# A change to a kernel

A Trainium2 kernel in Tile for eight cores. Each change is traced through the code before it is run; then its result is given, and at the end why.

## The inputs

From the reference program:

~~~python
kernel_name = 'mk_decoder_postln_d1_seqx_r8_6158b8'
~~~

The reference program's inputs, by name, type and shape, before any split over the cores:

~~~text
x: bfloat16 [32, 64, 128]
ctx_1024: bfloat16 [32, 64, 128]
L0_attn_in_proj_w: bfloat16 [384, 128]
L0_attn_in_proj_b: bfloat16 [384]
L0_attn_out_proj_w: bfloat16 [128, 128]
L0_attn_out_proj_b: bfloat16 [128]
L0_xattn_Wq: bfloat16 [128, 128]
L0_xattn_bq: bfloat16 [128]
L0_xattn_Wk: bfloat16 [128, 128]
L0_xattn_bk: bfloat16 [128]
L0_xattn_Wv: bfloat16 [128, 128]
L0_xattn_bv: bfloat16 [128]
L0_xattn_Wo: bfloat16 [128, 128]
L0_xattn_bo: bfloat16 [128]
L0_ffn_sW1: bfloat16 [1, 128, 512]
L0_ffn_sb1: bfloat16 [1, 512]
L0_ffn_sW2: bfloat16 [1, 512, 128]
L0_ffn_sb2: bfloat16 [1, 128]
L0_ffn_rW1: bfloat16 [15, 128, 256]
L0_ffn_rb1: bfloat16 [15, 256]
L0_ffn_rW2: bfloat16 [15, 256, 128]
L0_ffn_rb2: bfloat16 [15, 128]
L0_ffn_gW: bfloat16 [128, 15]
L0_ffn_gb: bfloat16 [15]
~~~

## The kernel

This version passes the check below.

~~~python
from concourse import mybir
import numpy as np
import ml_dtypes
AF = mybir.ActivationFunctionType
ALU = mybir.AluOpType
AX = mybir.AxisListType
BF = mybir.dt.bfloat16
F32 = mybir.dt.float32
EPS = 1e-5
def input_shard_spec():
    ax = ("core_a", "core_b", "hbm")
    return {"x": (None, ax, None), "ctx_1024": (ax, None, None)}
def _consts():
    p = np.arange(128)
    ident = np.eye(128)
    maskq = ((p[:, None] % 32) // 8 == np.arange(4)[None, :]).astype(np.float64)
    sel = np.zeros((128, 8, 32))
    for g in range(4):
        for b in range(8):
            sel[32 * g + b, b, :] = -1.0
    res = np.eye(128)
    res[0:127, 127] = -1.0
    res[127, :] = 0.0
    parts = [maskq, -ident, sel.reshape(128, 256), res, 2.0 * res]
    return np.concatenate(parts, axis=1).astype(ml_dtypes.bfloat16)
def kernel(tc, ins, outs):
    with tc.manual_schedule():
        _body(tc, ins, outs)
def _body(tc, ins, outs):
    nc = tc.nc
    out = outs[0]
    V, A, G, SP = nc.vector, nc.scalar, nc.gpsimd, nc.sync
    def mm(o, l, r, start=True, stop=True, tp=None):
        return nc.tensor.matmul(o, lhsT=l, rhs=r, start=start, stop=stop, skip_group_check=True, tile_position=tp)
    T = nc.tensor.transpose
    cd = nc.inline_tensor(_consts(), name="kconsts")
    with tc.sbuf_pool(name="sb", bufs=1) as pool, tc.psum_pool(name="ps", bufs=1) as pp:
        def sb(name, shape, dt=BF):
            return pool.tile(shape, dt, name=name)
        def ps(name, shape, bank, dt=F32):
            return pp.tile(shape, dt, name=name, offset=2048 * bank)
        xs = [sb(f"xs{t}", [128, 128]) for t in range(2)]
        xv = ins["x"].rearrange("s (t b) e -> t b s e", t=2)
        ct = sb("ct", [128, 644])
        ws = sb("ws", [128, 2, 128])
        wv = sb("wv", [128, 128])
        bz = sb("bz", [128, 640])
        cs = sb("cs", [128, 2, 128])
        wos = sb("wos", [128, 128])
        wx = sb("wx", [128, 2, 128])
        NW = 512 + 3840
        W = sb("W", [128, NW + 144])
        Wb = sb("Wb", [128, NW + 144])
        bxt = sb("bxt", [128, 4, 32])
        wop = sb("wop", [128, 2, 8, 128])
        vxb = sb("vxb", [128, 2, 16, 2, 32])
        res = sb("res", [128, 2, 128])
        rb2 = sb("rb2", [15, 128])
        w2s = sb("w2s", [128, 4, 128])
        w2r = sb("w2r", [128, 15, 2, 128])
        G.dma_start(out=xs[1][:], in_=xv[1])
        V.memset(bz[:].bitcast(F32), 0.0)
        G.dma_start(out=bz[0:1, 0:384], in_=ins["L0_attn_in_proj_b"][:].unsqueeze(0))
        ident = sb("ident", [128, 128])[:]
        G.memset(ident, 0.0)
        G.affine_select(out=ident, in_=ident, compare_op=ALU.not_equal, fill=1.0, base=0, pattern=[[-1, 128]],
                        channel_multiplier=1)
        wsv = ins["L0_attn_in_proj_w"].rearrange("(k p) i -> p k i", p=128)
        SP.dma_start(out=ws[:, 0:2], in_=wsv[:, 0:2])
        SP.dma_start(out=xs[0][:], in_=xv[0])
        SP.dma_start(out=ct[:], in_=cd[:, 0:644])
        A.preload_act_table_set("natural_log_exp_and_others")
        SP.dma_start(out=wv[:], in_=wsv[:, 2])
        SP.dma_start(out=cs[:], in_=ins["ctx_1024"].rearrange("n t e -> (n t) e").rearrange("(t p) e -> p t e", p=128))
        SP.dma_start(out=wos[:], in_=ins["L0_attn_out_proj_w"][:, :])
        for i, k in ((1, "v"), (0, "k")):
            SP.dma_start(out=wx[:, i, :], in_=ins["L0_xattn_W" + k][:, :])
        SP.dma_start(out=W[0:127, NW + 16:NW + 144], in_=ins["L0_xattn_Wq"][0:127, :])
        SP.dma_start(out=Wb[0:127, NW + 16:NW + 144], in_=ins["L0_xattn_Wq"][127:128, :].to_broadcast([127, 128]))
        SP.dma_start(out=W[0:127, 0:512], in_=ins["L0_ffn_sW1"][0, 0:127, :])
        SP.dma_start(out=Wb[0:127, 0:512], in_=ins["L0_ffn_sW1"][0, 127:128, :].to_broadcast([127, 512]))
        def load_w1(e0, e1):
            c = slice(512 + 256 * e0, 512 + 256 * e1)
            n = e1 - e0
            SP.dma_start(out=W[0:127, c].rearrange("d (e f) -> d e f", e=n),
                         in_=ins["L0_ffn_rW1"][e0:e1, 0:127, :].rearrange("e d f -> d e f"))
            SP.dma_start(out=Wb[0:127, c].rearrange("d (e f) -> d e f", e=n),
                         in_=ins["L0_ffn_rW1"][e0:e1, 127:128, :].rearrange("e d f -> d e f").to_broadcast([127, n, 256]))
        load_w1(0, 7)
        load_w1(7, 15)
        SP.dma_start(out=W[0:127, NW:NW + 15], in_=ins["L0_ffn_gW"][0:127, :])
        SP.dma_start(out=Wb[0:127, NW:NW + 15], in_=ins["L0_ffn_gW"][127:128, :].to_broadcast([127, 15]))
        ones = sb("ones", [128, 256])
        V.memset(ones[:], 1.0)
        V.memset(bxt[:].rearrange("p j d -> p (j d)").bitcast(F32), 0.0)
        epst = sb("epst", [128, 1], F32)
        V.memset(epst[:], EPS)
        mhalf = sb("mhalf", [128, 1], F32)
        V.memset(mhalf[:], -0.5)
        nm = sb("nm", [128, 4, 32])
        V.memset(nm[:], 0.0)
        vXf = sb("vX", [128, 1152])
        vX = vXf[:].rearrange("p (a q h b c) -> p a q h b c", a=2, q=4, h=4, b=4)
        V.memset(vXf[:].bitcast(F32), 0.0)
        yc1 = sb("yc1", [128, 2, 128])
        dr1 = [sb(f"dr1{t}", [128, 128]) for t in range(2)]
        x1s = sb("x1s", [128, 256])
        V.memset(x1s[96:128, :], 1.0)
        x2T = [sb(f"x2T{p}", [128, 128]) for p in range(2)]
        for p in range(2):
            V.memset(x2T[p][96:128, :], 1.0)
        G.dma_start(out=bz[0:1, 512:640], in_=ins["L0_xattn_bv"][:].unsqueeze(0))
        G.dma_start(out=bxt[0:16, :, 0:8], in_=ins["L0_xattn_bk"].rearrange("(c d) -> c d", d=8).unsqueeze(1).to_broadcast([16, 4, 8]))
        G.dma_start(out=bz[0:1, 384:512], in_=ins["L0_attn_out_proj_b"][:].unsqueeze(0))
        G.dma_start(out=W[127:128, NW + 16:NW + 144], in_=ins["L0_xattn_bq"][:].unsqueeze(0))
        G.dma_start(out=Wb[127:128, NW + 16:NW + 144], in_=cd[127:128, 388:516])
        wqp = sb("wqp", [128, 16, 32])
        G.memset(wqp[:].rearrange("p c d -> p (c d)").bitcast(F32), 0.0)
        for b4 in range(4):
            V.memset(vX[32 * b4:32 * b4 + 32, :, :, :, b4, 8:9].rearrange("p a q h c -> p (a q h) c"), 1.0)
        def late_loads():
            G.dma_start(out=res[0:127], in_=cd[0:127, 388:644].rearrange("p (a c) -> p a c", a=2))
            G.dma_start(out=res[127:128, 0, :], in_=ins["L0_xattn_bo"][:].unsqueeze(0))
            G.dma_start(out=res[127:128, 1, :], in_=ins["L0_ffn_sb2"][:, :])
            G.memset(wop[:].rearrange("p n c d -> p (n c d)").bitcast(F32), 0.0)
            wo2 = ins["L0_xattn_Wo"].rearrange("(g c d) e -> g d c e", g=2, c=8)
            for g in range(2):
                for n2 in range(2):
                    r = 64 * g + 32 * n2
                    G.dma_start(out=wop[r:r + 8, n2, :, :], in_=wo2[g])
        def late_loads2():
            G.dma_start(out=W[127:128, NW:NW + 15], in_=ins["L0_ffn_gb"][:].unsqueeze(0))
            G.dma_start(out=W[127:128, 0:512], in_=ins["L0_ffn_sb1"][:, :])
            G.dma_start(out=W[127:128, 512:NW], in_=ins["L0_ffn_rb1"].rearrange("e f -> (e f)").unsqueeze(0))
            G.dma_start(out=rb2[:], in_=ins["L0_ffn_rb2"][:, :])
        late_loads()
        def warm(cols, bank):
            wt = ps(f"warm{len(warms)}", [128, 512], bank)
            warms.append(wt)
            for c in range(cols, 0, -512):
                c = min(c, 512)
                mm(wt[:, 0:c], ident, ct[:, 0:c])
        warms = []
        def fold(a, b):
            V.tensor_tensor(W[0:127, a:b], W[0:127, a:b], Wb[0:127, a:b], ALU.subtract)
        maskq = ct[:, 0:4]
        negi = ct[:, 4:132]
        sel = ct[:, 132:388]
        xT = sb("xT", [128, 256])
        pwT = ps("pwT", [128, 2, 128], 5, BF)
        for k in range(2):
            T(pwT[:, k, :], ws[:, k, :], ident)
        for t in (0, 1):
            pxT = ps(f"pxT{t}", [128, 128], 4 if t == 0 else 2, BF)
            T(pxT[:], xs[t][:], ident)
            V.tensor_copy(xT[:, 128 * t:128 * t + 128], pxT[:])
        pQ = [ps(f"pQ{k}", [128, 256], 6 - 3 * k) for k in range(2)]
        maskf = sb("maskf", [128, 4], F32)
        V.tensor_copy(maskf[:], maskq)
        wT = sb("wT", [128, 3, 128])
        A.copy(wT[:, 0:2], pwT[:])
        pK = ps("pK", [128, 256], 7)
        pV = ps("pV", [128, 2, 128], 4)
        for t_, c in ((pQ[0], 0), (pQ[1], 0), (pK, 1)):
            mm(t_[:], wT[:, c, :], xT[:], stop=(c == 1))
            if c == 0:
                mm(t_[:], bz[:, 0:128], ones[:], start=False)
        pwV = ps("pwV", [128, 128], 5, BF)
        T(pwV[:], wv[:], ident)
        kT = sb("kT", [128, 8, 32])
        qbd = sb("qbd", [128, 8, 4, 32])
        pQv = [t_[:].rearrange("p (b s) -> p b s", b=8) for t_ in pQ]
        qv = V.tensor_tensor(qbd[:, :, 0:2].rearrange("p b h s -> p h b s"),
                             pQv[0].unsqueeze(1).to_broadcast([128, 2, 8, 32]),
                             maskq[:, 0:2].unsqueeze(2).unsqueeze(3).to_broadcast([128, 2, 8, 32]), ALU.mult)
        for h in (2, 3):
            qa = A.activation(qbd[:, :, h], pQv[1], AF.Copy, scale=maskf[:, h:h + 1])
            tc.declare_no_dep(qa.ins, qv.ins, reason="disjoint heads")
        V.tensor_copy(kT[:].rearrange("p b s -> p (b s)"), pK[:])
        V.tensor_copy(wT[:, 2], pwV[:])
        S1a = ps("S1a", [128, 4, 512], 0)
        for hq in range(4):
            r = slice(32 * hq, 32 * hq + 32)
            for b in range(8):
                mm(S1a[:, hq, 32 * b:32 * b + 32], qbd[r, b].rearrange("p h s -> p (h s)"), kT[r, b, :], tp=(32 * hq, 0))
        for bh in range(2):
            mm(pV[:, bh, :], ones[:, 0:128], bz[:, 256:384], start=(bh == 0), stop=False)
            mm(pV[:, bh, :], xT[:, 128 * bh:128 * bh + 128], wT[:, 2, :], start=False)
        cT = sb("cT", [128, 256])
        nmT = sb("nmT", [128, 128])
        wop_perm = sb("wosp", [128, 4, 4, 8])
        pT = sb("pT", [128, 4, 256])
        S1b = S1a[:, :, 256:512]
        red, ex1 = [], []
        V.tensor_copy(wop_perm[:], wos[:].rearrange("o (hq h d) -> o h hq d", hq=4, h=4))
        def half_mm(a, *args, **kw):
            m_ = mm(*args, **kw)
            for o in (red[1:] if a == 0 else ex1):
                tc.declare_no_dep(m_.ins, o.ins, reason="other banks")
        for a in range(2):
            red.append(V.tensor_reduce(nm[:, 2 * a:2 * a + 2, 0:8],
                            S1a[:, 2 * a:2 * a + 2, 0:256].rearrange("p q (b k) -> p q b k", k=32), AX.X, ALU.max))
        for b4 in range(4):
            r = slice(32 * b4, 32 * b4 + 32)
            A.copy(vX[r, :, :, :, b4, 0:8].rearrange("p a q h d -> p (a q h) d"), pV[r].rearrange("p a (g d) -> p (a g) d", d=8))
        pnT = [ps(f"pnT{a}", [128, 128], 5 + a, BF) for a in range(2)]
        def s1b(a):
            for hq in (2 * a, 2 * a + 1):
                r = slice(32 * hq, 32 * hq + 32)
                for bh in range(2):
                    for b4 in range(4):
                        b = 4 * bh + b4
                        half_mm(a, S1b[32 * b4:32 * b4 + 32, hq, 128 * bh:128 * bh + 128], kT[r, b, :],
                                qbd[r, b].rearrange("p h s -> p (h s)"), start=(bh == 0), stop=False, tp=(32 * hq, 32 * b4))
        def shift1(a):
            for hq in (2 * a, 2 * a + 1):
                r = slice(32 * hq, 32 * hq + 32)
                for bh in range(2):
                    half_mm(a, S1b[:, hq, 128 * bh:128 * bh + 128], sel[r, 128 * bh:128 * bh + 128], nmT[r, :],
                            start=False, tp=(32 * hq, 0))
        T(pnT[0][0:64, :], nm[:, 0:2].rearrange("p q b -> p (q b)"), ident)
        V.tensor_copy(nmT[0:64, :], pnT[0][0:64, :])
        s1b(0)
        T(pnT[1][:], nm[:].rearrange("p q b -> p (q b)"), ident)
        V.tensor_copy(nmT[64:128, :], pnT[1][64:128, :])
        shift1(0)
        ex1.append(A.activation(pT[:, 0:2, :], S1a[:, 0:2, 256:512], AF.Exp, scale=8.0 ** -0.5))
        s1b(1)
        shift1(1)
        ex1.append(A.activation(pT[:, 2:4, :], S1a[:, 2:4, 256:512], AF.Exp, scale=8.0 ** -0.5))
        pcT = ps("pcT", [128, 256], 7, BF)
        for t in range(2):
            T(pcT[:, 128 * t:128 * t + 128], cs[:, t, :], ident)
        V.tensor_copy(cT[:], pcT[:])
        poW = ps("poW", [128, 128], 4, BF)
        T(poW[:], wop_perm[:].rearrange("o h q d -> o (h q d)"), ident)
        owT = sb("owT", [128, 128])
        V.tensor_copy(owT[:], poW[:])
        V.memset(vxb[:, 0].rearrange("p h n d -> p (h n d)"), 0.0)
        V.tensor_tensor(wqp[:, :, 0:8], W[:, NW + 16:NW + 144].rearrange("e (c d) -> e c d", d=8),
                        Wb[:, NW + 16:NW + 144].rearrange("e (c d) -> e c d", d=8), ALU.subtract)
        A1 = ps("A1", [128, 2, 4, 4, 9], 5)
        pKx = ps("pKx", [128, 16, 64], 6)
        def kbias(k):
            mm(pKx[:, 8 * k:8 * k + 8, :], bxt[:].rearrange("c j d -> c (j d)"),
               ident[:, 8 * k:8 * k + 8].unsqueeze(2).to_broadcast([128, 8, 64]), stop=False)
        pVr = ps("pVr", [128, 2, 128], 4)
        for a in range(2):
            for hq in (2 * a, 2 * a + 1):
                for bh in range(2):
                    for h in range(4):
                        mm(A1[32 * h:32 * h + 32, bh, hq], pT[:, hq, 128 * bh + 32 * h:128 * bh + 32 * h + 32],
                           vX[:, bh, hq, h], tp=(0, 32 * h))
        for p in range(2):
            mm(pVr[:, p, :], cT[:, 128 * p:128 * p + 128], wx[:, 1, :], start=(p == 0), stop=False)
            mm(pVr[:, p, :], ones[:, 0:128], bz[:, 512:640], start=False)
        vr = sb("vr", [128, 2, 128])
        A.copy(vr[:], pVr[:])
        vd = nc.dram_tensor("vscratch", [256, 128], BF)
        SP.dma_start(out=vd[:, :].rearrange("(p t) e -> t p e", p=2), in_=vr[:])
        vd4 = vd[:, :].rearrange("(p n h r) (c d) -> p n r c h d", p=2, n=2, h=16, c=16)
        def vxb_load(p, eng):
            for n2 in range(2):
                for r4 in range(4):
                    eng.dma_start(out=vxb[64 * n2 + r4:64 * n2 + 64:4, p, :, n2, 0:8], in_=vd4[p, n2, r4])
        vxb_load(0, SP)
        SP.dma_start(out=w2s[:], in_=ins["L0_ffn_sW2"][0].rearrange("(p k) d -> p k d", k=4))
        for e in range(0, 15, 3):
            SP.dma_start(out=w2r[:, e:e + 3], in_=ins["L0_ffn_rW2"][e:e + 3].rearrange("e (p j) d -> p e j d", j=2))
        pY = [ps(f"pY{t}", [128, 128], t) for t in range(2)]
        for t in range(2):
            mm(pY[t][:], xT[:, 128 * t:128 * t + 128], ident, stop=False)
            mm(pY[t][:], ones[:, 0:128], bz[:, 384:512], start=False, stop=False)
        kbias(0)
        rc = sb("rc", [128, 2, 4, 4], F32)
        V.reciprocal(rc[:], A1[:, :, :, :, 8])
        om = sb("om", [128, 2, 4, 4, 8])
        oT = sb("oT", [128, 2, 128])
        for t in range(2):
            V.tensor_tensor(om[:, t].rearrange("p b q d -> p q b d"), A1[:, t, :, :, 0:8],
                            rc[:, t].unsqueeze(3).to_broadcast([128, 4, 4, 8]), ALU.mult)
        for t in range(2):
            V.transpose(oT[:, t, :], om[:, t].rearrange("p b q d -> p (b q d)"))
            mm(pY[t][:], oT[:, t, :], owT[:], start=False)
        def heads8(pt, wsrc, src, m=8, cr=range(16)):
            for c in cr:
                for j in range(4):
                    mm(pt[32 * j:32 * j + m, c, :], wsrc[:, m * c:m * c + m], src(j),
                       start=(m == 32 and c % 8 == 0), tp=(0, 32 * j))
        cTv = cT[:].rearrange("e (n hh j r) -> e n hh j r", n=4, hh=4, j=4)
        csrc = lambda j: cTv[:, :, :, j, :].rearrange("e n hh r -> e (n hh) r")
        kbias(1)
        heads8(pKx, wx[:, 0], csrc)
        warm(512, 4)
        st = sb("l1s", [128, 2, 6], F32)
        mv = sb("l1m", [128, 2, 2], F32)
        rs = sb("l1r", [128, 2], F32)
        for t in range(2):
            V.bn_stats(st[:, t, :], pY[t][:])
        for t in range(2):
            V.bn_aggr(mv[:, t, :], st[:, t, :])
        A.activation(rs[:], mv[:, :, 1], AF.Ln, bias=epst[:])
        A.activation(rs[:], rs[:], AF.Exp, scale=-0.5)
        x1sv = x1s[:].rearrange("e (s b) -> e b s", b=8)
        px1 = [ps(f"px1{t}", [128, 128], 2 + t) for t in range(2)]
        for t in range(2):
            V.tensor_scalar(yc1[:, t, :], pY[t][:], mv[:, t, 0:1], None, ALU.subtract)
        V.tensor_scalar(dr1[0][:], ident, rs[:, 0:1], None, ALU.mult)
        V.tensor_scalar(dr1[1][:], ident, rs[:, 1:2], None, ALU.mult)
        for t in range(2):
            mm(px1[t][:], yc1[:, t, :], dr1[t][:])
            cp = A.copy if t == 0 else V.tensor_copy
            cp(x1sv[0:127, 4 * t:4 * t + 4, :], px1[t][0:127].rearrange("e (b s) -> e b s", b=4))
        x1r = sb("x1r", [128, 8, 32])
        with tc.collective(replica_groups=[list(range(8))], shared_outs=[x1r[:]], sems=1) as cc:
            cc.remote_dma_broadcast_einops(x1r[:], x1s[:], remote_sem=cc.sems[0], rearrange="R p (S c) -> S p R c")
            cc.wait_inc(cc.sems[0], 16, acquire=[x1r[:]])
        warm(1536, 4)
        def pm(t):
            return t.rearrange("p c (g r) -> p c g r", r=4)
        kx = sb("kx", [128, 16, 16, 4])
        qx = sb("qx", [128, 16, 16, 4])
        A.copy(kx[:].rearrange("p g c r -> p c g r"), pm(pKx[:]))
        V.memset(vxb[:, 1].rearrange("p h n d -> p (h n d)"), 0.0)
        fold(0, 2304)
        x1tok = sb("x1tok", [128, 4, 8, 8])
        G.tensor_copy(x1tok[:], x1r[:].rearrange("e R (n b) -> e n R b", n=4))
        vxb_load(1, G)
        late_loads2()
        x1v = x1r[:].rearrange("e (hh jl) (n jh r) -> e hh jl n jh r", jl=2, n=4, jh=2)
        pQx = ps("pQx", [128, 16, 64], 4)
        heads8(pQx, wqp[:].rearrange("e c d -> e (c d)"),
               lambda j: x1v[:, :, j // 2, :, j % 2, :].rearrange("e hh n r -> e n hh r"), m=32)
        warm(1024, 0)
        qes = []
        qd = qx[:].rearrange("p g c r -> p c g r")
        for g in range(2):
            for k, eng in ((0, A.copy), (1, V.tensor_copy if g == 0 else A.copy)):
                qe = eng(qd[:, 8 * k:8 * k + 8, 8 * g:8 * g + 8], pm(pQx[:])[:, 8 * k:8 * k + 8, 8 * g:8 * g + 8])
                for o, oe in qes:
                    if (oe == A.copy) != (eng == A.copy) and (g, k) != (1, 1):
                        tc.declare_no_dep(qe.ins, o.ins, reason="disjoint heads")
                qes.append((qe, eng))
        kxv = kx[:].rearrange("p (n hh) c r -> p n hh (c r)", n=4)
        qxv = qx[:].rearrange("p (n hh) c r -> p n hh (c r)", n=4)
        S2 = [ps(f"S2{p}", [128, 4, 512], 4 * p) for p in range(2)]
        S2v = [S2[p][:, :, 0:256].rearrange("p j (h t) -> p j h t", h=4) for p in range(2)]
        E = [sb(f"E{p}", [128, 4, 4, 64]) for p in range(2)]
        En = [sb(f"En{p}", [128, 4, 4, 64]) for p in range(2)]
        ea = {}
        mx = sb("mx", [128, 2, 64])
        rcx = sb("rcx", [128, 2, 64])
        for p in range(2):
            if p == 1:
                warm(1536, 6)
            for n2 in range(2):
                n = 2 * p + n2
                for hh in range(4):
                    for j in range(4):
                        r = slice(32 * j, 32 * j + 8)
                        mm(S2v[p][64 * n2:64 * n2 + 64, j, hh, :], kxv[r, n, hh], qxv[r, n, hh],
                           start=(hh == 0), stop=False, tp=(32 * j, 64 * n2))
        def shift_exp(p):
            for k in range(2):
                for j in (2 * k, 2 * k + 1):
                    m_ = mm(S2v[p][:, j], negi, mx[:, p, :].unsqueeze(1).to_broadcast([128, 4, 64]), start=False)
                    if k == 1:
                        tc.declare_no_dep(m_.ins, ea[p, 0].ins, reason="other banks")
                ea[p, k] = A.activation(E[p][:, 2 * k:2 * k + 2].rearrange("p j h t -> p j (h t)"),
                                        S2[p][:, 2 * k:2 * k + 2, 0:256], AF.Exp, scale=128.0 ** -0.5)
        def norm(p):
            pD = S2[p][:, 0, 256:320]
            for i in range(16):
                m_ = mm(pD, ident, E[p][:, i // 4, i % 4, :], start=(i == 0), stop=(i == 15))
                if i < 8:
                    tc.declare_no_dep(m_.ins, ea[p, 1].ins, reason="other banks, other half of E")
        def recip(p):
            pD = S2[p][:, 0, 256:320]
            with nc.allow_low_precision(reason="softmax weights are bf16"):
                V.reciprocal(rcx[:, p, :], pD)
        def en(p, k):
            h2 = slice(2 * k, 2 * k + 2)
            V.tensor_tensor(En[p][:, :, h2, :], E[p][:, :, h2, :],
                            rcx[:, p, :].unsqueeze(1).unsqueeze(1).to_broadcast([128, 4, 2, 64]), ALU.mult)
        for p in range(2):
            V.tensor_reduce(mx[:, p, :], S2v[p].rearrange("p j h t -> p t j h"), AX.XY, ALU.max)
        fold(2304, 3584)
        shift_exp(0)
        norm(0)
        recip(0)
        en(0, 0)
        en(0, 1)
        shift_exp(1)
        obx = sb("obx", [128, 2, 8, 16, 4])
        A2 = [[ps(f"A2{p}{k}", [128, 8, 32], 4 * p + 1 + k) for k in range(2)] for p in range(2)]
        py = [ps(f"py{p}", [128, 128], 4 * p + 3) for p in range(2)]
        mvs = {}
        def x2_center(p):
            V.tensor_scalar(yc2[:, p, :], py[p][:], mvs[f"l2{p}"][0][:, 0:1], None, ALU.subtract)
        def x2_diag(p):
            V.tensor_scalar(dr2[:, p, :], ident, mvs[f"l2{p}"][1][:], None, ALU.mult)
        yc2 = sb("yc2", [128, 2, 128])
        dr2 = sb("dr2", [128, 2, 128])
        def ln_stats(name, y, act=False):
            s_ = sb(name + "s", [128, 6], F32)
            m_ = sb(name + "m", [128, 2], F32)
            r_ = sb(name + "r", [128, 1], F32)
            V.bn_stats(s_[:], y)
            V.bn_aggr(m_[:], s_[:])
            if act:
                A.activation(r_[:], m_[:, 1:2], AF.Ln, bias=epst[:])
                A.activation(r_[:], r_[:], AF.Exp, scale=-0.5)
                mvs[name] = (m_, r_)
                if name == "l20":
                    A.preload_act_table_set("gelu_and_others")
                return
            G.tensor_scalar(r_[:], m_[:, 1:2], EPS, None, ALU.add)
            G.tensor_tensor(r_[:], r_[:], mhalf[:], ALU.pow)
            mvs[name] = (m_, r_)
        def x1res(p):
            mm(py[p][:], x1tok[:, 2 * p:2 * p + 2].rearrange("e n R b -> e (n R b)"), res[:, 0, :], stop=False)
        def xattn(p, k):
            for h in range(8 * k, 8 * k + 8):
                for g in range(2):
                    mm(A2[p][h // 8][64 * g:64 * g + 64, h % 8, :], vxb[:, p, h].rearrange("q n d -> q (n d)"),
                       En[p][:, h % 4, h // 4, 32 * g:32 * g + 32], tp=(0, 64 * g))
        def obx_copy(p, k, eng):
            eng(obx[:, p, :, 8 * k:8 * k + 8].rearrange("q c h r -> q h c r"),
                A2[p][k][:].rearrange("q h (c r) -> q h c r", c=8))
        def outproj(p):
            for c in range(8):
                for n2 in range(2):
                    mm(py[p][64 * n2:64 * n2 + 64, :], obx[:, p, c].rearrange("q h r -> q (h r)"), wop[:, n2, c, :],
                       start=False, tp=(0, 64 * n2))
        warm(512, 0)
        x1res(0)
        xattn(0, 0)
        xattn(0, 1)
        fold(3584, NW + 15)
        obx_copy(0, 0, A.copy)
        obx_copy(0, 1, V.tensor_copy)
        norm(1)
        outproj(0)
        recip(1)
        ln_stats("l20", py[0][:], act=True)
        en(1, 0)
        x2_center(0)
        x2_diag(0)
        en(1, 1)
        warm(1536, 0)
        x1res(1)
        xattn(1, 0)
        def x2_finish(p):
            px2 = ps(f"px2{p}", [128, 128], 4 * p)
            mm(px2[:], yc2[:, p, :], dr2[:, p, :])
            V.tensor_copy(x2T[p][0:127, :], px2[0:127, :])
        gate = sb("gate", [128, 2, 15], F32)
        gT = [sb(f"gT{p}", [15, 128]) for p in range(2)]
        pl = {}
        def logits(p):
            pl[p] = ps(f"pl{p}", [128, 15], 3 + p)
            mm(pl[p][:], x2T[p][:], W[:, NW:NW + 15])
        rt = {n: sb("rt" + n, [128, 2, k], F32) for n, k in
              (("m8", 8), ("d", 15), ("th", 15), ("msk", 15), ("den", 15), ("ex", 15), ("sm", 1))}
        gbf = sb("gbf", [128, 2, 15])
        def router(p):
            m8, d, th, msk, den, ex, sm = (rt[n][:, p, :] for n in ("m8", "d", "th", "msk", "den", "ex", "sm"))
            lg = pl[p][:]
            V.max(m8, lg)
            V.tensor_tensor(d, lg, m8[:, 0:1].to_broadcast([128, 15]), ALU.subtract)
            V.tensor_tensor(msk, lg, m8[:, 2:3].to_broadcast([128, 15]), ALU.is_ge)
            yield
            A.activation(th, d, AF.Tanh, scale=0.5)
            yield
            V.tensor_scalar(den, th, -1.0, 1.0, ALU.mult, ALU.add)
            V.reciprocal(den, den)
            yield
            V.scalar_tensor_tensor(ex, th, 1.0, den, ALU.add, ALU.mult)
            V.tensor_reduce(sm, ex, AX.X, ALU.add)
            V.tensor_tensor(ex, ex, msk, ALU.mult)
            yield
            V.reciprocal(sm, sm)
            V.tensor_tensor(gate[:, p, :], ex, sm.to_broadcast([128, 15]), ALU.mult)
            V.tensor_copy(gbf[:, p, :], gate[:, p, :])
            yield
        def gate_T(p):
            pg = ps(f"pg{p}", [128, 128], 6 - p, BF)
            T(pg[0:15, :], gbf[:, p, :], ident)
            V.tensor_copy(gT[p][:], pg[0:15, :])
        w1sv = W[:, 0:512].rearrange("d (p k) -> d k p", k=4)
        w1rv = W[:, 512:NW].rearrange("d (e p j) -> d e j p", e=15, j=2)
        units = [[("s", k) for k in range(4)]]
        units += [[("r", e, j) for e in range(2 * v, min(2 * v + 2, 15)) for j in range(2)] for v in range(8)]
        NU = len(units)
        order = [list(range(NU)), list(range(1, NU)) + [0]]
        ygroups = [(1, 2), (3, 4), (5, 6), (7, 8)]
        yidx = {v: q for q, grp in enumerate(ygroups) for v in grp}
        hbs, Ys, ygs = {}, {}, {}
        F = [None, None]
        def up(u):
            p, v = u // NU, order[u // NU][u % NU]
            unit = units[v]
            H = ps(f"H{u}", [128, 4, 128], u % 4)
            for k, ch in enumerate(unit):
                w = w1sv[:, ch[1], :] if ch[0] == "s" else w1rv[:, ch[1], ch[2], :]
                mm(H[:, k, :], w, x2T[p][:], start=(k == 0))
            hb = sb(f"hb{u}", [128, 4, 128])
            A.activation(hb[:, 0:len(unit), :], H[:, 0:len(unit), :], AF.Gelu)
            if u == 2 * NU - 1:
                A.preload_act_table_set("natural_log_exp_and_others")
            hbs[u] = hb
        def resid(p):
            F[p] = ps(f"F{p}", [128, 128], 5 - p)
            mm(F[p][:], x2T[p][:], res[:, 1, :], start=True, stop=False)
        def down(u):
            p, v = u // NU, order[u // NU][u % NU]
            unit, hb = units[v], hbs[u]
            if v == 0:
                for k in range(4):
                    mm(F[p][:], hb[:, k, :], w2s[:, k, :], start=False, stop=False)
                return
            q = yidx[v]
            grp = ygroups[q]
            e0 = 2 * (grp[0] - 1)
            if v == grp[0]:
                Ys[p, q] = ps(f"Y{p}{q}", [128, 4, 128], 6 + q % 2)
            Y = Ys[p, q]
            for k in range(0, len(unit), 2):
                e = unit[k][1]
                for j in range(2):
                    mm(Y[:, e - e0, :], hb[:, k + j, :], w2r[:, e, j, :], start=(v == grp[0] and k == 0 and j == 0), stop=False)
            if v == grp[-1]:
                ne = min(e0 + 2 * len(grp), 15) - e0
                yg = sb(f"yg{p}{q}", [128, 4, 128])
                V.tensor_tensor(yg[:, 0:ne, :], Y[:, 0:ne, :],
                                gate[:, p, e0:e0 + ne].unsqueeze(2).to_broadcast([128, ne, 128]), ALU.mult)
                while ne > 1 and (p, q) and p == 0 and q < 3:
                    h = ne // 2
                    G.tensor_tensor(yg[:, 0:h, :], yg[:, 0:h, :], yg[:, ne - h:ne, :], ALU.add)
                    ne = ne - h
                ygs[p, q] = (yg, ne)
        def acc(p, q):
            yg, ne = ygs[p, q]
            for k in range(ne):
                mm(F[p][:], ident, yg[:, k, :], start=False)
        def bias2(p):
            mm(F[p][:], gT[p][:], rb2[:], start=False)
        def stats3(p):
            ln_stats(f"l3{p}", F[p][:], act=(p == 1))
            V.tensor_scalar(yc3[p][:], F[p][:], mvs[f"l3{p}"][0][:, 0:1], None, ALU.subtract)
        pieces = [[(0, 128)], [(0, 64), (64, 128)]]
        ov = out.rearrange("(R p n) (u q) e -> p (n u) R (q e)", R=8, p=2, q=4)
        every = [[sb(f"every{p}{k}", [(b - a) // 4, 8, 512]) for k, (a, b) in enumerate(pieces[p])] for p in range(2)]
        yo = [sb(f"yo{p}", [128, 128]) for p in range(2)]
        def finish(p):
            (V if p else G).tensor_scalar(yo[p][:], yc3[p][:], mvs[f"l3{p}"][1][:], None, ALU.mult)
            with tc.collective(replica_groups=[list(range(8))], shared_outs=[t[:] for t in every[p]], sems=len(pieces[p])) as cc:
                for k, (a, b) in enumerate(pieces[p]):
                    cc.remote_dma_broadcast_einops(every[p][k][:], yo[p][a:b], remote_sem=cc.sems[k],
                                                   repeat="R (p q) f -> S p R (q f)", sizes={"q": 4})
                for k, (a, b) in enumerate(pieces[p]):
                    cc.wait_inc(cc.sems[k], 16, acquire=[every[p][k][:]])
                    SP.dma_start(out=ov[p, a // 4:b // 4], in_=every[p][k][:])
        yc3 = [sb(f"yc3{p}", [128, 128], F32) for p in range(2)]
        rg = [router(p) for p in range(2)]
        x2_finish(0)
        logits(0)
        obx_copy(1, 0, V.tensor_copy)
        next(rg[0])
        up(0)
        next(rg[0])
        up(1)
        xattn(1, 1)
        next(rg[0])
        obx_copy(1, 1, V.tensor_copy)
        up(2)
        resid(0)
        next(rg[0])
        next(rg[0])
        def stats2():
            ln_stats("l21", py[1][:])
            x2_center(1)
        extra = {0: [lambda: outproj(1), stats2], 3: [lambda: x2_finish(1)], 5: [lambda: logits(1)], 7: [lambda: resid(1), lambda: acc(0, 0)],
                 9: [lambda: acc(0, 1)], 10: [lambda: bias2(0), lambda: acc(0, 3), lambda: acc(0, 2), lambda: stats3(0)],
                 13: [lambda: finish(0)], 14: [lambda: gate_T(1)],
                 17: [lambda: acc(1, 0), lambda: acc(1, 1), lambda: bias2(1), lambda: acc(1, 2), lambda: acc(1, 3), lambda: stats3(1)]}
        for d in range(2 * NU):
            if d + 3 < 2 * NU:
                up(d + 3)
            if d == 2:
                x2_diag(1)
            if d == 8:
                gate_T(0)
            if d >= 6:
                next(rg[1], None)
            down(d)
            for f in extra.get(d, ()):
                f()
        finish(1)
~~~

## The check

Each version is built for the chip and then run in the instruction-level simulator with its race detector on. The run must end, and the outputs must be finite and agree with the reference within bounds. A version can fail by a data race, a semaphore race, a deadlock, NaN or inf, wrong values, a read of memory that it has not written, or a refusal by the build. The simulator fills memory that was never written with NaN and refuses most reads of bytes that still belong to an earlier tile. Tile gives a tile its slot at its first write; tiles of one tag take their slots in the order in which the code first writes them, while other ready work may be reordered; a deadlock over slots is found when the kernel is built.

## Change 1, to the kernel above

~~~diff
--- before.py
+++ after.py
@@ -39,8 +39,8 @@
             return pool.tile(shape, dt, name=name)
         def ps(name, shape, bank, dt=F32):
             return pp.tile(shape, dt, name=name, offset=2048 * bank)
-        xs = [sb(f"xs{t}", [128, 128]) for t in range(2)]
-        xv = ins["x"].rearrange("s (t b) e -> t b s e", t=2)
+        xs = sb("xs", [128, 2, 128])
+        xv = ins["x"].rearrange("s (t b) e -> b s t e", t=2)
         ct = sb("ct", [128, 644])
         ws = sb("ws", [128, 2, 128])
         wv = sb("wv", [128, 128])
@@ -58,16 +58,15 @@
         rb2 = sb("rb2", [15, 128])
         w2s = sb("w2s", [128, 4, 128])
         w2r = sb("w2r", [128, 15, 2, 128])
-        G.dma_start(out=xs[1][:], in_=xv[1])
+        G.dma_start(out=xs[:], in_=xv)
         V.memset(bz[:].bitcast(F32), 0.0)
-        G.dma_start(out=bz[0:1, 0:384], in_=ins["L0_attn_in_proj_b"][:].unsqueeze(0))
         ident = sb("ident", [128, 128])[:]
         G.memset(ident, 0.0)
         G.affine_select(out=ident, in_=ident, compare_op=ALU.not_equal, fill=1.0, base=0, pattern=[[-1, 128]],
                         channel_multiplier=1)
+        G.dma_start(out=bz[0:1, 0:384], in_=ins["L0_attn_in_proj_b"][:].unsqueeze(0))
         wsv = ins["L0_attn_in_proj_w"].rearrange("(k p) i -> p k i", p=128)
         SP.dma_start(out=ws[:, 0:2], in_=wsv[:, 0:2])
-        SP.dma_start(out=xs[0][:], in_=xv[0])
         SP.dma_start(out=ct[:], in_=cd[:, 0:644])
         A.preload_act_table_set("natural_log_exp_and_others")
         SP.dma_start(out=wv[:], in_=wsv[:, 2])
@@ -152,32 +151,37 @@
             T(pwT[:, k, :], ws[:, k, :], ident)
         for t in (0, 1):
             pxT = ps(f"pxT{t}", [128, 128], 4 if t == 0 else 2, BF)
-            T(pxT[:], xs[t][:], ident)
+            T(pxT[:], xs[:, t, :], ident)
             V.tensor_copy(xT[:, 128 * t:128 * t + 128], pxT[:])
         pQ = [ps(f"pQ{k}", [128, 256], 6 - 3 * k) for k in range(2)]
+        pbq = ps("pbq", [128, 1], 7)
+        mm(pbq[:], bz[:, 0:128], ones[:, 0:1])
         maskf = sb("maskf", [128, 4], F32)
         V.tensor_copy(maskf[:], maskq)
+        bq = sb("bq", [128, 1], F32)
+        V.tensor_copy(bq[:], pbq[:])
+        maskb = sb("maskb", [128, 4], F32)
+        V.tensor_scalar(maskb[:], maskf[:], bq[:], None, ALU.mult)
         wT = sb("wT", [128, 3, 128])
         A.copy(wT[:, 0:2], pwT[:])
         pK = ps("pK", [128, 256], 7)
         pV = ps("pV", [128, 2, 128], 4)
-        for t_, c in ((pQ[0], 0), (pQ[1], 0), (pK, 1)):
-            mm(t_[:], wT[:, c, :], xT[:], stop=(c == 1))
-            if c == 0:
-                mm(t_[:], bz[:, 0:128], ones[:], start=False)
+        for t_, c in ((pQ[1], 0), (pQ[0], 0), (pK, 1)):
+            mm(t_[:], wT[:, c, :], xT[:])
         pwV = ps("pwV", [128, 128], 5, BF)
         T(pwV[:], wv[:], ident)
         kT = sb("kT", [128, 8, 32])
         qbd = sb("qbd", [128, 8, 4, 32])
         pQv = [t_[:].rearrange("p (b s) -> p b s", b=8) for t_ in pQ]
-        qv = V.tensor_tensor(qbd[:, :, 0:2].rearrange("p b h s -> p h b s"),
-                             pQv[0].unsqueeze(1).to_broadcast([128, 2, 8, 32]),
-                             maskq[:, 0:2].unsqueeze(2).unsqueeze(3).to_broadcast([128, 2, 8, 32]), ALU.mult)
-        for h in (2, 3):
-            qa = A.activation(qbd[:, :, h], pQv[1], AF.Copy, scale=maskf[:, h:h + 1])
-            tc.declare_no_dep(qa.ins, qv.ins, reason="disjoint heads")
-        V.tensor_copy(kT[:].rearrange("p b s -> p (b s)"), pK[:])
+        qas = [A.activation(qbd[:, :, h], pQv[1], AF.Identity, scale=maskf[:, h:h + 1], bias=maskb[:, h:h + 1]) for h in (2, 3)]
+        qv = V.scalar_tensor_tensor(qbd[:, :, 0:2].rearrange("p b h s -> p h b s"),
+                                    pQv[0].unsqueeze(1).to_broadcast([128, 2, 8, 32]), bq[:],
+                                    maskq[:, 0:2].unsqueeze(2).unsqueeze(3).to_broadcast([128, 2, 8, 32]), ALU.add, ALU.mult)
+        for qa in qas:
+            tc.declare_no_dep(qv.ins, qa.ins, reason="disjoint heads")
+        A.copy(kT[:].rearrange("p b s -> p (b s)"), pK[:])
         V.tensor_copy(wT[:, 2], pwV[:])
+        V.memset(vxb[:, 0].rearrange("p h n d -> p (h n d)"), 0.0)
         S1a = ps("S1a", [128, 4, 512], 0)
         for hq in range(4):
             r = slice(32 * hq, 32 * hq + 32)
@@ -190,44 +194,49 @@
         nmT = sb("nmT", [128, 128])
         wop_perm = sb("wosp", [128, 4, 4, 8])
         pT = sb("pT", [128, 4, 256])
-        S1b = S1a[:, :, 256:512]
-        red, ex1 = [], []
         V.tensor_copy(wop_perm[:], wos[:].rearrange("o (hq h d) -> o h hq d", hq=4, h=4))
-        def half_mm(a, *args, **kw):
-            m_ = mm(*args, **kw)
-            for o in (red[1:] if a == 0 else ex1):
-                tc.declare_no_dep(m_.ins, o.ins, reason="other banks")
+        S1c = ps("S1c", [128, 2, 512], 5)
+        S1b = [S1c[:, :, 0:256], S1a[:, 0:2, 256:512]]
+        pnT = [ps("pnT0", [128, 128], 7, BF)[:], S1a[:, 2, 256:320].bitcast(BF)]
+        red = []
+        def s1b(a):
+            for k in range(2):
+                r = slice(64 * a + 32 * k, 64 * a + 32 * k + 32)
+                for bh in range(2):
+                    for b4 in range(4):
+                        b = 4 * bh + b4
+                        m_ = mm(S1b[a][32 * b4:32 * b4 + 32, k, 128 * bh:128 * bh + 128], kT[r, b, :],
+                                qbd[r, b].rearrange("p h s -> p (h s)"), start=(bh == 0), stop=False, tp=(64 * a + 32 * k, 32 * b4))
+                        if a:
+                            tc.declare_no_dep(m_.ins, red[1].ins, reason="other banks")
+        def shift1(a):
+            for k in range(2):
+                r = slice(64 * a + 32 * k, 64 * a + 32 * k + 32)
+                for bh in range(2):
+                    mm(S1b[a][:, k, 128 * bh:128 * bh + 128], sel[r, 128 * bh:128 * bh + 128], nmT[r, :],
+                       start=False, tp=(64 * a + 32 * k, 0))
+        def exp1(a):
+            A.activation(pT[:, 2 * a:2 * a + 2, :], S1b[a], AF.Exp, scale=8.0 ** -0.5)
+        def vx_copy(b4, eng):
+            r = slice(32 * b4, 32 * b4 + 32)
+            eng(vX[r, :, :, :, b4, 0:8].rearrange("p a q h d -> p (a q h) d"), pV[r].rearrange("p a (g d) -> p (a g) d", d=8))
         for a in range(2):
             red.append(V.tensor_reduce(nm[:, 2 * a:2 * a + 2, 0:8],
                             S1a[:, 2 * a:2 * a + 2, 0:256].rearrange("p q (b k) -> p q b k", k=32), AX.X, ALU.max))
-        for b4 in range(4):
-            r = slice(32 * b4, 32 * b4 + 32)
-            A.copy(vX[r, :, :, :, b4, 0:8].rearrange("p a q h d -> p (a q h) d"), pV[r].rearrange("p a (g d) -> p (a g) d", d=8))
-        pnT = [ps(f"pnT{a}", [128, 128], 5 + a, BF) for a in range(2)]
-        def s1b(a):
-            for hq in (2 * a, 2 * a + 1):
-                r = slice(32 * hq, 32 * hq + 32)
-                for bh in range(2):
-                    for b4 in range(4):
-                        b = 4 * bh + b4
-                        half_mm(a, S1b[32 * b4:32 * b4 + 32, hq, 128 * bh:128 * bh + 128], kT[r, b, :],
-                                qbd[r, b].rearrange("p h s -> p (h s)"), start=(bh == 0), stop=False, tp=(32 * hq, 32 * b4))
-        def shift1(a):
-            for hq in (2 * a, 2 * a + 1):
-                r = slice(32 * hq, 32 * hq + 32)
-                for bh in range(2):
-                    half_mm(a, S1b[:, hq, 128 * bh:128 * bh + 128], sel[r, 128 * bh:128 * bh + 128], nmT[r, :],
-                            start=False, tp=(32 * hq, 0))
+        s1b(0)
+        vx_copy(0, A.copy)
         T(pnT[0][0:64, :], nm[:, 0:2].rearrange("p q b -> p (q b)"), ident)
-        V.tensor_copy(nmT[0:64, :], pnT[0][0:64, :])
-        s1b(0)
-        T(pnT[1][:], nm[:].rearrange("p q b -> p (q b)"), ident)
+        A.copy(nmT[0:64, :], pnT[0][0:64, :])
+        s1b(1)
+        vx_copy(1, A.copy)
+        shift1(0)
+        exp1(0)
+        T(pnT[1], nm[:].rearrange("p q b -> p (q b)"), ident)
         V.tensor_copy(nmT[64:128, :], pnT[1][64:128, :])
-        shift1(0)
-        ex1.append(A.activation(pT[:, 0:2, :], S1a[:, 0:2, 256:512], AF.Exp, scale=8.0 ** -0.5))
-        s1b(1)
         shift1(1)
-        ex1.append(A.activation(pT[:, 2:4, :], S1a[:, 2:4, 256:512], AF.Exp, scale=8.0 ** -0.5))
+        vx_copy(2, V.tensor_copy)
+        vx_copy(3, V.tensor_copy)
+        exp1(1)
         pcT = ps("pcT", [128, 256], 7, BF)
         for t in range(2):
             T(pcT[:, 128 * t:128 * t + 128], cs[:, t, :], ident)
@@ -236,9 +245,6 @@
         T(poW[:], wop_perm[:].rearrange("o h q d -> o (h q d)"), ident)
         owT = sb("owT", [128, 128])
         V.tensor_copy(owT[:], poW[:])
-        V.memset(vxb[:, 0].rearrange("p h n d -> p (h n d)"), 0.0)
-        V.tensor_tensor(wqp[:, :, 0:8], W[:, NW + 16:NW + 144].rearrange("e (c d) -> e c d", d=8),
-                        Wb[:, NW + 16:NW + 144].rearrange("e (c d) -> e c d", d=8), ALU.subtract)
         A1 = ps("A1", [128, 2, 4, 4, 9], 5)
         pKx = ps("pKx", [128, 16, 64], 6)
         def kbias(k):
@@ -307,6 +313,8 @@
             V.tensor_scalar(yc1[:, t, :], pY[t][:], mv[:, t, 0:1], None, ALU.subtract)
         V.tensor_scalar(dr1[0][:], ident, rs[:, 0:1], None, ALU.mult)
         V.tensor_scalar(dr1[1][:], ident, rs[:, 1:2], None, ALU.mult)
+        V.tensor_tensor(wqp[:, :, 0:8], W[:, NW + 16:NW + 144].rearrange("e (c d) -> e c d", d=8),
+                        Wb[:, NW + 16:NW + 144].rearrange("e (c d) -> e c d", d=8), ALU.subtract)
         for t in range(2):
             mm(px1[t][:], yc1[:, t, :], dr1[t][:])
             cp = A.copy if t == 0 else V.tensor_copy
~~~

### Trace

1. The hunks in order.
- `xs` becomes one tile `[128, 2, 128]`. `xv` becomes `b s t e`, and one `G.dma_start` replaces one G and one SP DMA.
- The `bz[0:1, 0:384]` DMA moves behind `affine_select` on G.
- New `pbq` (PSUM bank 7), `bq`, `maskb`. The bias matmuls leave `pQ`, and the order becomes pQ[1], pQ[0], pK.
- `qbd` heads 2 and 3 use `AF.Identity` with scale and bias. Heads 0 and 1 use `scalar_tensor_tensor`. `kT` copy moves to A, and the `vxb[:, 0]` memset moves up.
- New `S1c` (banks 5 and 6). `S1b[0]` lies there, `S1b[1]` in banks 0 and 1 of `S1a`, `pnT[0]` in bank 7, `pnT[1]` in bank 2 of `S1a`. The `vX` copies are split between A and V.
- The `wqp` subtract moves behind `dr1`.

2. `G.dma_start(out=xs[:], in_=xv)`. Per core x is `[32, 8, 128]`. The source dims are b: step 128 count 4, s: 1024 × 32, t: 512 × 2, e: 1 × 128. Destination partition p = 32b + s holds t, then e, so element order matches. The old form gave `xs[t]` the order (b s) e, the same rows, and `T(pxT[:], xs[:, t, :], ident)` takes the same 128×128 block. Does a four-dim source build? b×s do not nest, and t's 512 is not 128; only s and t merge, 1024 = 512 × 2, which leaves three dims. The old transfers had three dims. The Trainium skill states no dim limit for a plain DMA, so this remains an open build risk.

3. `bz`: `V.memset(bz...)` precedes the row-0 DMA in code, and Tile orders the write after write. `mm(pbq[:], bz[:, 0:128], ones[:, 0:1])` gives sum over p of bz[p, m], which is the q bias of column m, because rows 1..127 are zero. `ones` is set by `V.memset(ones[:], 1.0)` earlier. The bias is therefore one value per partition m, where `pQ` has its channels. This closes.

4. Values of `qbd`. Before: (Q + b)·mask. Heads 2 and 3 now: scale·Q + bias = mask·Q + mask·b, from `V.tensor_scalar(maskb[:], maskf[:], bq[:], None, ALU.mult)`. Heads 0 and 1: (Q + bq)·maskq from `ALU.add, ALU.mult`. These are equal. The skill's ScalarE page names identity among the cheap fillers of every table set, so the preloaded set serves it.

5. Legality of the `scalar_tensor_tensor`: one PSUM tensor input (`pQv[0]`), one SBUF input, and an fp32 `[128, 1]` scalar. The skill's PSUM page allows one PSUM tensor input on VectorE. Do three free dims fit? The output has h: 32 × 2, b: 128 × 8, s: 1 × 32, which do not merge. `tensor_tensor` carried these patterns before. The skill's scalar-operand page says the three-3-D-pattern layout has no immediates, but this scalar is a pointer, and the page gives no layout for this instruction. This is a second open build risk, without a line that decides it.

6. `declare_no_dep(qv.ins, qa.ins)`: qv writes heads 0:2, qas write heads 2 and 3; qv reads bank 6, qas read bank 3. Bytes and banks are disjoint. Both engines read `bq`/`maskf`/`maskb` after V wrote them, and those edges are not removed.

7. Bank 7: pbq is read by `V.tensor_copy(bq[:], pbq[:])`; pK comes next on PE and waits for that release. V's copy needs only pbq, so there is no cycle. pK is read by `A.copy(kT...)`, then pnT0 is written, then read by `A.copy(nmT[0:64...])`, then pcT. Each reader precedes the next owner in code, and `pKx` over banks 6 and 7 follows pcT's copy.

8. Bank 5: pwT (A.copy), pwV (`V.tensor_copy(wT[:, 2]...)`), S1c, A1. Bank 6: pQ[0] (qv), S1c, pKx. `exp1(0)` is the last reader of S1c, and it precedes A1 and `kbias(0)` in code. `S1c` is 2·512·4 = 4096 bytes, exactly banks 5 and 6.

9. `s1b(0)`, k = 0: r = 0:32, tp (0, 32·b4), bank 5. The bh = 0 matmul starts each quadrant, and bh = 1 finds clear bits in columns 128..255 and overwrites. k = 1: r = 32:64, bank 6. `s1b(1)`: r = 64:96 in bank 0 and 96:128 in bank 1. These match old hq = 2, 3; pT[:, 2:4] receives them through `exp1(1)`.

10. Is `s1b(1)` over banks 0 and 1 safe with the edge to `red[1]` removed? `red[1]` reads banks 2 and 3 only, so no bank is shared. `red[0]` reads banks 0 and 1, and must come first: `T(pnT[0][0:64, :], nm[:, 0:2]...)` precedes on PE and reads what `red[0]` writes. Row tiles 2 and 3 now write banks that row tiles 0 and 1 wrote; those writes finished before `red[0]` read them, so no two row tiles meet in a bank.

11. `pnT[1] = S1a[:, 2, 256:320].bitcast(BF)`: 64 fp32 words are 128 bf16 values, in bank 2. The transpose has unit step and an even count on a 4-byte boundary, so each element lands at its address. It clears bank 2's bits, but nothing accumulates there afterwards. It reads `nm` from `red[1]`, so bank 2's reduction is finished. V then reads `pnT[1][64:128, :]`, all written. `shift1(1)` needs `nmT[64:128]`, so PE's next writes in banks 0 and 1 meet no reader.

12. `shift1(0)` reads nmT rows 0:32 and 32:64, written by A; row 32·hq + b and `sel[r, ...]` keep their indices. V's later write to nmT rows 64:128 is disjoint. Later `exp1(0)` reads banks 5 and 6 while PE writes bank 2: disjoint.

13. `vx_copy` 0, 1 on A and 2, 3 on V read pV in bank 4. They use rows 0:64 and 64:128, different quadrants, so a simultaneous read does not collide by the skill's PSUM page. Each b4 writes its own vX rows and columns 0:8; column 8 and the zeros were set earlier. poW reuses bank 4 after all four copies in code, and none of the copies waits on poW.

14. The moved ops: `vxb[:, 0]` is zeroed before `vxb_load(0, SP)`. `wqp` is filled before `heads8(pQx, wqp...)`, its only reader, and its G memset comes earlier. `fold` covers no column from NW+16 up.

15. Weighing: values, banks and orders close. The riskiest new access is `s1b(1)` in banks 0 and 1 without the `red[1]` edge, closed by `T(pnT[0][0:64, :], nm[:, 0:2]...)` on the same queue. What remains is a refusal at the build, for the four-dim x DMA or the three-free-dim `scalar_tensor_tensor`; no printed line establishes either. A pass is the likelier outcome.

Verdict before the run: it passes the check (chance of passing: 69 in 100).

### Result

The version was refused by the build.

~~~text
AssertionError: scalar_tensor_tensor: in1 lowers to [[644, 128], [1, 2], [0, 8], [0, 32]], which has 3 free dimensions of more than one element; the compiler back end takes at most two besides the partition dimension (contiguous dimensions merge: slice or rearrange the operand so that they do, or issue one scalar_tensor_tensor per outer index) (the compiler back end: "ScalarTensorTensor instruction requires 2D or 3D inputs")
~~~

## Trying a fix

Step 5 named this build risk. The message shows it in `in1`, the broadcast of `maskq[:, 0:2]`: steps and counts [1, 2], [0, 8], [0, 32], three free dimensions against two allowed. The output, [32, 2], [128, 8], [1, 32], has three as well. One instruction per head removes the outer 2.

~~~diff
--- before.py
+++ after.py
@@ -175,9 +175,9 @@
         pQv = [t_[:].rearrange("p (b s) -> p b s", b=8) for t_ in pQ]
         qas = [A.activation(qbd[:, :, h], pQv[1], AF.Identity, scale=maskf[:, h:h + 1], bias=maskb[:, h:h + 1]) for h in (2, 3)]
-        qv = V.scalar_tensor_tensor(qbd[:, :, 0:2].rearrange("p b h s -> p h b s"),
-                                    pQv[0].unsqueeze(1).to_broadcast([128, 2, 8, 32]), bq[:],
-                                    maskq[:, 0:2].unsqueeze(2).unsqueeze(3).to_broadcast([128, 2, 8, 32]), ALU.add, ALU.mult)
-        for qa in qas:
-            tc.declare_no_dep(qv.ins, qa.ins, reason="disjoint heads")
+        for h in (0, 1):
+            qv = V.scalar_tensor_tensor(qbd[:, :, h], pQv[0], bq[:],
+                                        maskq[:, h:h + 1].unsqueeze(2).to_broadcast([128, 8, 32]), ALU.add, ALU.mult)
+            for qa in qas:
+                tc.declare_no_dep(qv.ins, qa.ins, reason="disjoint heads")
         A.copy(kT[:].rearrange("p b s -> p (b s)"), pK[:])
         V.tensor_copy(wT[:, 2], pwV[:])
~~~

Each head writes [128, 8], [1, 32] in `qbd`, reads 256 contiguous PSUM columns and broadcasts one mask column over 8 and 32, so no operand exceeds two free dimensions. The values stay (Q + bq)·mask. Heads 0 and 1 remain disjoint from heads 2 and 3, so the removed edges are still sound. The four-dimensional x load and the later bank reuse have not been tested by this failed build, but the trace finds no fault there. Chance of passing: 77 in 100.

The patched version passed the check.

The pass confirms that one instruction per head is accepted with correct values; the patched version was not run on a chip. It cures the fault for the check, and each of its two instructions still declares no dependence on both `qas`, four declarations in place of two. It gives up the single instruction for heads 0 and 1, which becomes two.

## Why change 1 failed

The rule that decides the case is the message's own: a `scalar_tensor_tensor` operand may keep at most two dimensions of more than one element besides the partition dimension, after contiguous ones merge. The two zero-step axes count separately.

Before the change, the same views went through `V.tensor_tensor(..., ALU.mult)`, and the build accepted them for that instruction.

On a chip. The build refuses this version, so no program exists and nothing reaches a chip.

The trace in hindsight. Step 5 met the fault and left it open. It counted the output's three unmerged free dimensions, "h: 32 × 2, b: 128 × 8, s: 1 × 32", then leaned on "`tensor_tensor` carried these patterns before", which concerns another instruction. The change replaced the instruction and kept the views, so the old acceptance settled nothing for the new one. The step did not make the same count for `in1`, the operand that the build refused. The numeric limit itself stands in the message.

Step 15 kept this risk in view but still called a pass likelier. Its other open risk, the four-dimensional x DMA of step 2, also stands in the patched version, which passed, so it was not a fault.

To carry over. When `tensor_tensor` is replaced by `scalar_tensor_tensor`, count the free dimensions of each operand after merging, broadcast axes included: the back end takes at most two besides the partition dimension, though `tensor_tensor` was accepted with three.
